# A change to a kernel

A Trainium2 kernel in raw Bass. Each change is traced through the code before it is run; then its result is given, and at the end why.

## The inputs

The reference program's inputs, by name, type and shape:

~~~text
L0_attn_hidden_states: float32 [16, 256, 128]
L0_attn_Wq: float32 [128, 128]
L0_attn_Wk: float32 [128, 128]
L0_attn_Wv: float32 [128, 128]
L0_attn_conv_q: float32 [128, 4]
L0_attn_conv_k: float32 [128, 4]
L0_attn_conv_v: float32 [128, 4]
L0_attn_Wb: float32 [4, 128]
L0_attn_Wmix: float32 [4, 128]
L0_attn_norm_w: float32 [32]
L0_attn_Wo: float32 [128, 128]
L0_ffn_Wq: float32 [128, 128]
L0_ffn_bq: float32 [128]
L0_ffn_Wk: float32 [128, 128]
L0_ffn_bk: float32 [128]
L0_ffn_Wv: float32 [128, 128]
L0_ffn_bv: float32 [128]
L0_ffn_Wo: float32 [128, 128]
L0_ffn_bo: float32 [128]
L0_ffn_gW: float32 [128, 8]
L0_ffn_gb: float32 [8]
L0_ffn_W1: float32 [8, 128, 256]
L0_ffn_b1: float32 [8, 256]
L0_ffn_W2: float32 [8, 256, 128]
L0_ffn_b2: float32 [8, 128]
L0_ffn_ln1_g: float32 [128]
L0_ffn_ln1_b: float32 [128]
L0_ffn_ln2_g: float32 [128]
L0_ffn_ln2_b: float32 [128]
L1_attn_w_in: float32 [128, 512]
L1_attn_conv_w: float32 [256, 1, 4]
L1_attn_conv_b: float32 [256]
L1_attn_w_B: float32 [256, 16]
L1_attn_w_C: float32 [16, 256]
L1_attn_w_out: float32 [256, 128]
L1_ffn_Wg: float32 [8, 128]
L1_ffn_W1: float32 [8, 256, 128]
L1_ffn_W2: float32 [8, 128, 256]
L1_ffn_W3: float32 [8, 256, 128]
L2_attn_w1: float32 [128, 128]
L2_attn_w2: float32 [128, 128]
L2_attn_v: float32 [128, 1]
L2_ffn_centroids: float32 [8, 128]
L2_ffn_ln_g: float32 [128]
L2_ffn_ln_b: float32 [128]
L2_ffn_w1: float32 [8, 128, 512]
L2_ffn_b1: float32 [8, 512]
L2_ffn_w2: float32 [8, 512, 128]
L2_ffn_b2: float32 [8, 128]
L3_attn_pos_embed: float32 [4, 256, 128]
L3_attn_W_Q: float32 [16, 128, 64]
L3_attn_b_Q: float32 [16, 64]
L3_attn_W_K: float32 [16, 128, 64]
L3_attn_b_K: float32 [16, 64]
L3_attn_W_V: float32 [16, 128, 64]
L3_attn_b_V: float32 [16, 64]
L3_attn_W_O: float32 [16, 64, 128]
L3_attn_b_O: float32 [128]
L3_ffn_gate_w: float32 [6, 128]
L3_ffn_gate_b: float32 [6]
L3_ffn_ew1: float32 [6, 128, 128]
L3_ffn_ew2: float32 [6, 128, 128]
L3_ffn_ew3: float32 [6, 128, 128]
L3_ffn_fc1: float32 [128, 128]
L3_ffn_fc2: float32 [128, 128]
L3_ffn_fc3: float32 [128, 128]
~~~

## The kernel

This version passes the check below. Parts that the changes do not touch are left out, as marked.

~~~python
from contextlib import ExitStack, contextmanager
import concourse.bass as bass
import numpy as np
from concourse import mybir
F32 = mybir.dt.float32
BF16 = mybir.dt.bfloat16
I32 = mybir.dt.int32
ALU = mybir.AluOpType
ACT = mybir.ActivationFunctionType
AX = mybir.AxisListType
P = 128
D = 128
BATCH = 16
SEQ = 256
# ... lines 15 to 17 left out
GT = GB * P
GRP = TOK // GT
# ... lines 20 to 37 left out
        self.engine, self.sem, self.count = engine, sem, 0
# ... lines 39 to 45 left out
    def sb(self, name, shape, dt=F32):
        return self.ctx.enter_context(self.nc.sbuf_tensor(name, shape, dt))
    def psum(self, name, shape, dt=F32):
        return self.ctx.enter_context(self.nc.psum_tensor(name, shape, dt))
def opening(nc, c, m, h, pairs):
    with phase(nc, ["filled", "cut", "zero", "same", "clear", "loaded_sp", "loaded_act"]) as (block, _, sems):
# ... lines 52 to 65 left out
        def _(pool):
# ... lines 67 to 84 left out
            for n in range(CPB):
                part = slice(n * CHUNK, (n + 1) * CHUNK)
# ... lines 87 to 102 left out
WINDOW = 16
# ... lines 104 to 120 left out
        self.xnt = mem.sb("xn_ch", [P, TOK])
# ... lines 122 to 137 left out
        mem = Memory(nc, ctx)
# ... lines 139 to 145 left out
        self.bias = mem.sb(name + "_bias", [P, GRP, GB])
# ... lines 147 to 294 left out
def norm_and_norm(nc, c, st, second, columns, cent, score, fetch, fetched, ready, ffn, ffn_fetched, landed):
    E = cent.shape[1]
    with ExitStack() as ctx:
        mem = Memory(nc, ctx)
# ... lines 299 to 302 left out
        bias = mem.sb("n2_bias", [P, GRP, GB])
# ... lines 304 to 434 left out
def experts(nc, c, st, name, src_ch, w_tok, n_exp, chunks, func, w1, w2, b1=None, w3=None, b2=None, residual=None, ready=(), spent=(),
# ... lines 436 to 441 left out
    with ExitStack() as ctx:
        mem = Memory(nc, ctx)
# ... lines 444 to 449 left out
        py = [mem.psum(f"{name}_py{k}", [P, GB, D]) for k in range(2)]
# ... lines 451 to 454 left out
        if choice:
            logits, gate_b = choice
            prob = mem.sb(name + "_prob", [P, BLK, n_exp])
# ... lines 458 to 468 left out
        with phase(nc, [name + "_" + n for n in names], GRP // G, spent=list(spent) + (first.sems + second.sems if closing else [])) as (block, i, sems):
# ... lines 470 to 480 left out
            def _(pe):
# ... lines 482 to 507 left out
                def bias(g):
# ... lines 509 to 578 left out
            def _(dve):
                def add(x):
# ... lines 581 to 587 left out
                    for j in range(GB):
                        y, now = py[x % 2][:, j, :], acc[:, g, j, :]
# ... lines 590 to 592 left out
                        if e == 0 and biased:
                            now = residual[:, g * GB + j, :]
# ... lines 595 to 684 left out
CHUNK = 32
HEADS = 4
HD = 32
CPB = P // CHUNK
# ... lines 689 to 705 left out
def project(nc, c, st, m, w3, taps, w_gates, fetch, fetched):
# ... lines 707 to 713 left out
    with ExitStack() as ctx:
        mem = Memory(nc, ctx)
# ... lines 716 to 718 left out
        xs = mem.sb("gp_x", [P, 2, GT])
# ... lines 720 to 729 left out
        with nc.allow_non_contiguous_dma(reason="128 biases, one to a partition"), phase(nc, names) as (block, _, sems):
# ... lines 731 to 733 left out
            def turn_of(t, n):
# ... lines 735 to 738 left out
            def _(pe):
# ... lines 740 to 755 left out
                def triangle(t):
# ... lines 757 to 759 left out
                    for g in range(SG):
                        cols = slice(t * GT + g * P, t * GT + (g + 1) * P)
# ... lines 762 to 778 left out
            def _(act):
# ... lines 780 to 783 left out
                def save_triangle(t):
# ... lines 785 to 787 left out
                    for j in range(2):
                        part = slice(j * CHUNK, (j + 1) * CHUNK)
# ... lines 790 to 806 left out
            def _(dve):
# ... lines 808 to 817 left out
                def save_triangle(t):
# ... lines 819 to 821 left out
                    for j in range(2, CPB):
                        part = slice(j * CHUNK, (j + 1) * CHUNK)
# ... lines 824 to 848 left out
            def _(pool):
                pool.memset(eps[:, :], 1e-6).then_inc(set_, 1)
                for t in range(CH + 1):
# ... lines 852 to 855 left out
                    if t >= 1:
                        for n in range(2):
                            pool.wait_ge(silu_ready, turn_of(t - 1, n))
# ... lines 859 to 872 left out
def recur(nc, c, st, m, w_o, norm_w, inv, eps, fetch, fetched):
    with ExitStack() as ctx:
        mem = Memory(nc, ctx)
# ... lines 876 to 887 left out
        px = mem.psum("gr_px", [P, SG, P])
        py = mem.psum("gr_py", [P, SG, P])
        pu = mem.psum("gr_pu", [P, SG, P])
        po = mem.psum("gr_po", [P, SG, P])
        ps = [mem.psum(f"gr_ps{n}", [P, SG, P]) for n in range(CPB)]
# ... lines 893 to 896 left out
        with phase(nc, names) as (block, _, sems):
# ... lines 898 to 918 left out
            def _(pe):
                def scores(t, first):
                    for g in range(SG):
                        for h, bank in ((first, px), (first + 1, py)):
                            part = slice(h * HD, (h + 1) * HD)
                            cols = block_cols(t, g)
                            ins = pe.matmul(bank[:, g, :], m.k_ch[part, cols], by_seq[part, g * CPB:(g + 1) * CPB, t, :], start=True, stop=True)
                    ins.then_inc(attn_ready, 1)
                def to_tokens(t):
# ... lines 928 to 930 left out
                    ins.then_inc(turn_ready, 1)
                def values(t):
                    pe.wait_ge(in_ready, 3 * t + 2)
                    pe.wait_ge(inv_loaded[t % 2], 16 * CPB * (t // 2 + 1))
                    for g in range(SG):
                        for h in range(HEADS):
                            part = slice(h * HD, (h + 1) * HD)
# ... lines 938 to 942 left out
                def keys(t):
                    for g in range(SG):
                        for h in range(HEADS):
                            part = slice(h * HD, (h + 1) * HD)
                            ins = pe.matmul(px[part, g, :], k_in[:, t % 2, g, part], inv[:, t % 2, h, g, :], start=True, stop=True)
                    ins.then_inc(wt_ready, 1)
                def from_state(t):
                    pe.wait_ge(state_saved, CPB * t)
                    pe.wait_ge(wt_saved, t + 1)
                    for g in range(SG):
                        for j in range(CPB):
                            cols = slice(g * P + j * CHUNK, g * P + (j + 1) * CHUNK)
# ... lines 955 to 969 left out
                def inside(t):
                    pe.wait_ge(u_saved, t + 1)
                    pe.wait_ge(attn_saved, HEADS * (t + 1))
                    for g in range(SG):
                        for h in range(HEADS):
                            part = slice(h * HD, (h + 1) * HD)
# ... lines 976 to 1021 left out
            def _(act):
                def save_tokens(t):
                    act.wait_ge(turn_ready, t + 1)
                    act.activation(k_tok[:, t % 2, :, :], px[:, :, :], ACT.Copy).then_inc(tok_saved, 1)
# ... lines 1026 to 1028 left out
                def save_keys(t):
                    act.wait_ge(wt_ready, t + 1)
                    act.activation(wt[:, :], px[:, :, :].rearrange("p g x -> p (g x)"), ACT.Copy).then_inc(wt_saved, 1)
# ... lines 1032 to 1034 left out
                def root(t):
                    act.wait_ge(power_sum, t + 1)
                    act.activation(power[:, t % 2, :], power[:, t % 2, :], ACT.Sqrt, bias=eps[:, 0:1]).then_inc(root_ready, 1)
# ... lines 1038 to 1060 left out
            def _(dve):
# ... lines 1062 to 1075 left out
                def take(t):
                    dve.wait_ge(o_ready, t + 1)
                    now = o[:, t % 2, :, :]
# ... lines 1079 to 1082 left out
                    dve.tensor_tensor(now, now, v_rest[:, t % 3, :, :], ALU.add).then_inc(mixed, 1)
# ... lines 1084 to 1154 left out
        self.wo = mem.sb("l0a_wo", [P, D])
# ... lines 1156 to 1158 left out
        self.bo = mem.sb("l0a_bo", [P, D])
# ... lines 1160 to 1171 left out
def layers01(nc, c, st, a, landed, band, gathered, scattered):
    E, F = 8, 256
    U = E * F // P
    with ExitStack() as ctx:
        mem = Memory(nc, ctx)
# ... lines 1177 to 1218 left out
        mem = Memory(nc, ctx)
# ... lines 1220 to 1249 left out
        mem = Memory(nc, ctx)
# ... lines 1251 to 1254 left out
        sent = nc.dram_tensor("l1x_sent", (TOK, D), F32, kind="Internal").ap()
        made = nc.dram_tensor("l1x_made", (TOK, D), F32, kind="Internal").ap()
        layer1(nc, c, st, (w_in, taps, conv_b, w_b, w_c, w_out), next_ready, (w1, w3, w2), ffn, next_ffn_fetched, score, sent, made, band,
               gathered, scattered, landed, [next_fetched, next_ffn_fetched])
def attention16(nc, c, st, m, h, inv, eps, at, fetched, count):
    HEADS, HD, ROW = 16, 8, 32
    QUADS = HEADS // 4
    SCALE = HD ** -0.5
    ALL = BATCH * QUADS
    PAIRS = 2 * ALL
# ... lines 1265 to 1268 left out
    def jobs(m):
# ... lines 1270 to 1291 left out
    with ExitStack() as ctx:
        mem = Memory(nc, ctx)
        wq, wk, wv, wo, bq, bk, bv, bo, v, peak = h.wq, h.wk, h.wv, h.wo, h.bq, h.bk, h.bv, h.bo, h.v, h.peak
        q = mem.sb("l0a_q", [P, 2, QUADS, SEQ])
        k = mem.sb("l0a_k", [P, 2, QUADS, SEQ])
        prob = mem.sb("l0a_prob", [P, 2, 4, 2, SEQ])
# ... lines 1298 to 1302 left out
        ps = [mem.psum(f"l0a_ps{n}", [P, 2, 2, SEQ]) for n in range(2)]
        pst = mem.psum("l0a_pst", [P, 2, 2, SEQ])
        px = mem.psum("l0a_px", [P, 2, SEQ])
# ... lines 1306 to 1309 left out
        with phase(nc, names, spent=[fetched]) as (block, _, sems):
            (scores_ready, max_ready, turned_scores_ready, exp_ready, px_ready, q_saved, px_free, pz_ready, pz_free,
             recip_ready, base_ready, tri_loaded, invert_step, inverted, tri_stored) = sems
# ... lines 1313 to 1349 left out
            def _(pe):
                pe.wait_ge(fetched, count)
                def scores(m):
                    here, there = [], []
                    if m < PAIRS:
                        b, s, heads = heads_of(m)
                        pe.wait_ge(px_free, x_turn["qk", m // 2] + 1)
                        if m >= 2:
                            pe.wait_ge(max_ready, m - 1)
# ... lines 1359 to 1361 left out
                    if 0 <= n < PAIRS:
                        b, s, heads = heads_of(n)
                        pe.wait_ge(px_free, x_turn["turn", n // 2] + 1)
                        if n >= 1:
                            pe.wait_ge(exp_ready, n)
                        there = [(t, j, g, k[ROW * g:ROW * g + ROW, b % 2, s, t * P:(t + 1) * P], q[ROW * g:ROW * g + ROW, b % 2, s, :])
                                 for t in range(2) for j, g in enumerate(heads)]
                    for i in range(4):
                        if here:
                            t, j, g, left, right = here[i]
                            ins = pe.matmul(ps[m % 2][:, j, t, :], left, right, start=True, stop=True)
                            if i == 3:
                                ins.then_inc(scores_ready, 1)
# ... lines 1375 to 1379 left out
                def qk(n):
                    if x_turn["qk", n]:
                        pe.wait_ge(px_free, x_turn["qk", n])
# ... lines 1383 to 1385 left out
                    pe.matmul(px[:, 1, :], wk[:, 4 * s:4 * s + 4, :], x, start=True, stop=True).then_inc(px_ready, 1)
                def turn(n):
                    pe.wait_ge(px_free, x_turn["turn", n])
                    pe.wait_ge(max_ready, 2 * n + 2)
# ... lines 1390 to 1393 left out
                def pv(n):
# ... lines 1395 to 1397 left out
                    pe.wait_ge(exp_ready, 2 * n + 2)
# ... lines 1399 to 1433 left out
            def _(act):
                act.wait_ge(fetched, count)
                def save_q(n):
                    act.wait_ge(px_ready, x_turn["qk", n] + 1)
# ... lines 1438 to 1440 left out
                    act.activation(q[:, (n // QUADS) % 2, s, :], px[:, 0, :], ACT.Identity, bias=bq[:, s:s + 1]).then_inc(q_saved, 1)
                def exp(n):
                    act.wait_ge(turned_scores_ready, n + 1)
                    if n // 2 >= 2:
                        act.wait_ge(pz_ready, z_turn["pv", n // 2 - 2] + 1)
                    pair = slice(2 * (n % 2), 2 * (n % 2) + 2)
                    act.activation(prob[:, (n // 2) % 2, pair, :, :].rearrange("p g t s -> p g (t s)"),
                                   pst[:, :, :, :].rearrange("p g t s -> p g (t s)"), ACT.Exp, scale=SCALE).then_inc(exp_ready, 1)
                def save_z(n):
                    act.wait_ge(pz_ready, z_turn["pv", n] + 1)
                    act.activation(z[:, n % 2, :], pz[:, 0, :], ACT.Copy).then_inc(pz_free, 1)
# ... lines 1452 to 1455 left out
                def save_flip(b):
                    act.wait_ge(pz_ready, z_turn["flip", b] + 1)
                    act.activation(zt[:, :], pz[:, 0, :], ACT.Identity, bias=bv[:, 0:1]).then_inc(pz_free, 1)
# ... lines 1459 to 1473 left out
            def _(dve):
                dve.wait_ge(fetched, count)
                link = Chain(dve, recip_ready)
                def save_k(n):
# ... lines 1478 to 1481 left out
                    dve.tensor_scalar(k[:, (n // QUADS) % 2, s, :], px[:, 1, :], bk[:, s:s + 1], None, ALU.add).then_inc(px_free, 1)
                def highest(m):
                    n = m // 2
                    dve.wait_ge(scores_ready, m + 1)
# ... lines 1486 to 1488 left out
                    dve.tensor_reduce(to, ps[m % 2][:, :, :, :], AX.X, ALU.max, negate=True).then_inc(max_ready, 1)
                def add_peak(n):
                    dve.wait_ge(px_ready, x_turn["turn", n] + 1)
                    mine = q[:, (n // QUADS) % 2, n % QUADS, :]
                    dve.tensor_tensor(mine, mine, px[:, 0, :], ALU.add).then_inc(px_free, 1)
# ... lines 1494 to 1532 left out
def layer1(nc, c, st, w, ready, w_ffn, fetch, fetched, score, sent, made, band, gathered, scattered, landed, spent):
# ... lines 1534 to 1537 left out
    E, T, ROUNDS, V = 8, 3, 12, 5
# ... lines 1539 to 1544 left out
    with ExitStack() as ctx:
        mem = Memory(nc, ctx)
# ... lines 1547 to 1573 left out
        part = mem.sb("l1c_part", [P, E])
# ... lines 1575 to 1583 left out
        what = mem.sb("l1x_what", [P, 2, BLK, GB, V], BF16)
# ... lines 1585 to 1600 left out
        py = mem.psum("l1x_py", [P, GB, D])
# ... lines 1602 to 1608 left out
        with phase(nc, names, spent=spent) as (block, _, sems):
# ... lines 1610 to 1670 left out
            def _(pe):
                pe.wait_ge(*ready)
                x_at = st.xnt[:, :].rearrange("p (s l) -> p s l", s=BATCH)
                def convolve(g, n, first=0, last=TAPS):
# ... lines 1675 to 1682 left out
                    if last == TAPS:
                        ins.then_inc(x_ready, 1)
                def project(g, n):
# ... lines 1686 to 1689 left out
                    pe.matmul(p_zo[:, :], w_in[:, CH + n, :], st.xnt[:, g * GT:(g + 1) * GT], start=True, stop=True).then_inc(z_ready, 1)
# ... lines 1691 to 1828 left out
            def _(act):
                act.wait_ge(*ready)
                def save_z(g, n):
                    act.wait_ge(z_ready, CH * g + n + 1)
                    if g >= 2:
                        act.wait_ge(yz_ready, CH * (g - 2) + n + 1)
                    act.activation(zs[:, g % 2, n, :], p_zo[:, :], ACT.Silu).then_inc(z_saved, 1)
                def activate(g, n):
                    act.wait_ge(x_ready, CH * g + n + 1)
                    if g >= 2:
                        act.wait_ge(b_ready, g - 1)
                    act.activation(xc[:, g % 2, n, :, :], p_x[:, :, :], ACT.Silu, bias=conv_b[:, n:n + 1]).then_inc(xc_ready, 1)
# ... lines 1841 to 1858 left out
                def weigh(e):
                    act.wait_ge(down_ready, e + 1)
                    if e >= 2:
                        act.wait_ge(scattered, 16 * GB * (e - 1))
                    act.wait_ge(found_ready, e + 1)
                    for j in range(GB):
                        ins = act.activation(y[:, e % 2, j, :], py[:, j, :], ACT.Copy, scale=weight[:, e, j:j + 1])
                    ins.then_inc(y_saved, 1)
                act.wait_ge(shifted, 1)
                act.activation(expo[:, :, :], expo[:, :, :], ACT.Exp).then_inc(exp_ready, 1)
# ... lines 1869 to 1893 left out
            def _(dve):
                dve.wait_ge(*ready)
                step = Chain(dve, choose_step)
                wide, spread, cols = [P, BLK, E, T], [P, E, BLK], [P, E, T + 1]
# ... lines 1898 to 1950 left out
                def find_ties():
# ... lines 1952 to 1954 left out
                    dve.tensor_reduce(part[:, :], chosen[:, :, :], AX.X, ALU.add).then_inc(part_ready, 1)
# ... lines 1956 to 1968 left out
                def weigh_chosen():
                    dve.wait_ge(exp_ready, 1)
# ... lines 1971 to 2071 left out
def layer2_mix_and_choose(nc, c, st, band, w1, w2, v, ready, scores, chosen, slot, second, src_tok, sent, made, n_exp, count, spent, early):
    KG = 4
# ... lines 2074 to 2086 left out
    T = WAYS - 1
# ... lines 2088 to 2091 left out
    with ExitStack() as ctx:
        mem = Memory(nc, ctx)
# ... lines 2094 to 2099 left out
        prob = mem.sb("l2_prob", [P, 2 * BATCH, WINDOW])
# ... lines 2101 to 2104 left out
        ps = [mem.psum(f"l2_ps{n}", [P, 2 * SEQ]) for n in range(2)]
# ... lines 2106 to 2121 left out
        part = mem.sb("l2c_part", [P, 1])
# ... lines 2123 to 2125 left out
        before = mem.sb("l2c_before", [P, BLK + 1])
# ... lines 2127 to 2157 left out
        with phase(nc, names, spent=spent) as (block, _, sems):
# ... lines 2159 to 2164 left out
            def _(sp):
                sp.wait_ge(*ready)
                sp.dma_start(made.rearrange("(b p) d -> p b d", p=P), st.xn[:, :, :]).then_inc(seeded, 16)
                def store(b, sem):
                    rows = band[b * SEQ * PITCH:(b + 1) * SEQ * PITCH]
                    dst = bass.AP(rows.tensor, rows.offset, [[PITCH + 1, P], [P * (PITCH + 1), 2], [1, WINDOW]])
                    sp.dma_start(dst, prob[:, 2 * b:2 * b + 2, :]).then_inc(sem, 16)
                def load(b):
                    rows = band[b * SEQ * PITCH:(b + 1) * SEQ * PITCH].rearrange("(n p w) -> p n w", p=P, w=PITCH)
                    if b >= 2 * SET:
                        sp.wait_ge(turn_ready, b - 2 * SET + 1)
# ... lines 2176 to 2194 left out
            def _(pe):
# ... lines 2196 to 2199 left out
                def project_again(b):
                    pe.matmul(pp[b % 2][:, 1, :], w1[:, :], st.xnt[:, b * SEQ:(b + 1) * SEQ], start=True, stop=True).then_inc(proj_ready, 1)
# ... lines 2202 to 2214 left out
                def turn_rows(b):
# ... lines 2216 to 2225 left out
                    ins.then_inc(turn_ready, 1)
                def weigh(b):
                    pe.wait_ge(turn_saved, b + 1)
                    if b == LATE:
                        pe.wait_ge(pq_saved, 2 * BATCH)
                    if b >= LATE + 2:
                        pe.wait_ge(out_saved, b - 1)
                    elif 1 <= b < LATE:
                        pe.wait_ge(out_saved, b)
                    for t in range(2):
                        for s in range(2):
                            ins = pe.matmul(out_in(b)[:, t * D:(t + 1) * D], turned[:, b % 2, 2 * t + s, :], st.xn[:, 2 * b + s, :],
                                            start=(s == 0), stop=(s == 1))
                    ins.then_inc(out_ready, 1)
# ... lines 2240 to 2245 left out
                def count_over(e, s):
# ... lines 2247 to 2251 left out
                    elif s == ROUNDS:
                        pe.wait_ge(part_ready, (ROUNDS + 1) * (e + 1))
                        pe.matmul(p_count[:, 0:1], c.ones[:, :], part[:, 0:1], start=True, stop=True).then_inc(count_ready, 1)
# ... lines 2255 to 2291 left out
            def _(act):
                def save(b):
                    act.wait_ge(proj_ready, b + 1)
                    if b >= 2:
                        act.wait_ge(sum_ready, BEATS * (b - 1))
                    act.activation(padded[:, b % 2, BEFORE:BEFORE + SEQ], pp[b % 2][:, 0, :], ACT.Copy).then_inc(pq_saved, 1)
                    act.activation(q[:, b % 2, :], pp[b % 2][:, 1, :], ACT.Copy).then_inc(pq_saved, 1)
                def save_rows(b):
                    act.wait_ge(turn_ready, b + 1)
# ... lines 2301 to 2309 left out
                def open_weights(g):
                    act.wait_ge(shifted, g + 1)
                    act.activation(weights(g), weights(g), ACT.Exp).then_inc(exp_ready, 1)
                act.wait_ge(zero_set, 1)
                save(0)
                for m in range(BATCH + LAG + 1):
                    if m < BATCH:
                        for n in range(CHUNKS):
                            act.wait_ge(sum_ready, BEATS * m + SUMMED[n])
                            part = th[:, m % 2, n * KG:(n + 1) * KG, :]
                            act.activation(part, part, ACT.Tanh).then_inc(tanh_ready, 1)
# ... lines 2321 to 2337 left out
            def _(pool):
# ... lines 2339 to 2355 left out
                for b in range(BLK):
                    pool.indirect_dma_start(sent[:, :], bass.IndirectOffsetOnAxis(slot[:, b:b + 1], 0), src_tok[:, b, :], None)\
# ... lines 2358 to 2360 left out
            def _(dve):
                link = Chain(dve, dve_step)
                def add(b, k):
# ... lines 2364 to 2369 left out
                    windows = bass.AP(one.tensor, one.offset, [one.ap[0], [1, wide], [1, SEQ]])
                    dve.tensor_tensor(th[:, b % 2, first:first + wide, :], windows, q[:, b % 2, :].unsqueeze(1).to_broadcast([P, wide, SEQ]),
                                      ALU.add).then_inc(sum_ready, 1)
                def save_scores(b):
# ... lines 2374 to 2376 left out
                    dve.tensor_copy(score[:, b % 2, :], ps[b % 2][:, 0:SEQ]).then_inc(score_saved, 1)
# ... lines 2378 to 2382 left out
                def share(g):
                    spread = [P, 2 * (FIRSTS[g + 1] - FIRSTS[g]), WINDOW]
                    dve.wait_ge(exp_ready, g + 1)
# ... lines 2386 to 2402 left out
                def count_front(e, s):
# ... lines 2404 to 2410 left out
                    elif s == ROUNDS:
# ... lines 2412 to 2415 left out
                        dve.tensor_reduce(part[:, 0:1], got, AX.X, ALU.add).then_inc(part_ready, 1)
# ... lines 2417 to 2430 left out
                def count_back(e, s):
                    if s < ROUNDS:
                        dve.wait_ge(count_ready, (ROUNDS + 1) * e + s + 1)
                        step(dve.tensor_scalar(over[:, :], p_count[:, 0:T], count - 0.5, None, ALU.is_ge, ALU.add, accum_out=kept[:, :]))
# ... lines 2435 to 2489 left out
def layers23(nc, c, st, a, out, landed, band, returned):
    E, F = 8, 512
    U = E * F // P
    sent = nc.dram_tensor("l2x_sent", (TOK, ROW), F32, kind="Internal").ap()
    made = nc.dram_tensor("l2x_made", (TOK, D), F32, kind="Internal").ap()
    with ExitStack() as ctx:
        mem = Memory(nc, ctx)
# ... lines 2497 to 2504 left out
        with ExitStack() as inner:
# ... lines 2506 to 2518 left out
            bias = a["L2_ffn_b2"]
            ffn = [(w1[:, :, :], a["L2_ffn_w1"]), (w2[:, :, :], a["L2_ffn_w2"]), (b1[:, :], a["L2_ffn_b1"]),
                   (b2[:, :, :], bass.AP(bias.tensor, bias.offset, [[0, P], [D, E], [1, D]]))]
# ... lines 2522 to 2524 left out
        NEXT, HEADS, HD = 6, 16, 64
        PAIRS = HEADS // 2
        mem = Memory(nc, ctx)
# ... lines 2528 to 2532 left out
        next_fetched, next_ffn_fetched = (ctx.enter_context(nc.semaphore("l3_" + n)) for n in ("fetched", "ffn_fetched"))
        with ExitStack() as inner:
            mem = Memory(nc, inner)
            wq = mem.sb("l3_wq", [P, PAIRS, P])
            wk = mem.sb("l3_wk", [P, PAIRS, P])
            wv = mem.sb("l3_wv", [P, HEADS * HD])
            wo = mem.sb("l3_wo", [P, PAIRS, D])
            bq = mem.sb("l3_bq", [P, PAIRS])
            bk = mem.sb("l3_bk", [P, PAIRS])
            bv = mem.sb("l3_bv", [P, PAIRS])
            bo = mem.sb("l3_bo", [P, D])
            next_fetch = [(gw[:, :], a["L3_ffn_gate_w"]), (gb[:, :], a["L3_ffn_gate_b"]),
                          (wq[:, :, :], a["L3_attn_W_Q"]), (wk[:, :, :], a["L3_attn_W_K"]), (wv[:, :], a["L3_attn_W_V"]),
                          (wo[:, :, :], a["L3_attn_W_O"]), (bq[:, :], a["L3_attn_b_Q"]), (bk[:, :], a["L3_attn_b_K"]),
                          (bv[:, :], a["L3_attn_b_V"]), (bo[:, :], a["L3_attn_b_O"])]
            ready = (next_fetched, 16 * len(next_fetch))
            routed_experts(nc, c, st, sent, made, E, F // P, w1, w2, b1, b2, columns, (ffn_fetched, 16 * len(ffn)), [ffn_fetched], returned, arrived, early)
            layer_norm(nc, c, "norm3", st.x, None, st.xnt, combined=st, fetch=next_fetch, fetched=next_fetched,
                       router=(gw, logits, "p b e -> p b e"), ready=(ready,), spent=arrived, landed=arrived)
            fetch = [(next_w1[:, 0:NEXT, :], a["L3_ffn_ew1"]), (next_w3[:, 0:NEXT, :], a["L3_ffn_ew3"]),
                     (next_w2[:, 0:NEXT, :], a["L3_ffn_ew2"]), (next_w1[:, NEXT, :], a["L3_ffn_fc1"]),
                     (next_w3[:, NEXT, :], a["L3_ffn_fc2"]), (next_w2[:, NEXT, :], a["L3_ffn_fc3"])]
            layer3_attention(nc, c, st, (wq, wk, wv, wo, bq, bk, bv, bo), ready, fetch, next_ffn_fetched, [next_fetched],
                             logits, gb, w_tok, w1)
        experts(nc, c, st, "l3e", st.xnt, w_tok, NEXT + 1, 1, ACT.Silu, next_w1, next_w2, w3=next_w3,
                ready=((next_ffn_fetched, 16 * len(fetch)),), spent=[next_ffn_fetched], out=out)
def layer3_attention(nc, c, st, w, ready, fetch, fetched, spent, logits, gate_b, w_tok, spare):
    HEADS, HD = 16, 64
    PAIRS = HEADS // 2
# ... lines 2562 to 2575 stand in the diff
    by_dve = [sum(j[0] != "v" for j in order[:n]) for n in range(len(order) + 1)]
    with ExitStack() as ctx:
# ... lines 2578 to 2584 stand in the diff
        prob = mem.sb("l3_prob", [P, 4, 2, 3 * P])
        turned = mem.sb("l3_prob_t", [P, 2, 2, 3 * P])
        neg_max = mem.sb("l3_neg_max", [P, 4, 2, 2])
        total = mem.sb("l3_total", [P, 4, 2, 2])
        E = logits.shape[2]
        small = mem.sb("l3r_small", [P, BLK])
        spare = spare.rearrange("p u c -> p (u c)")
        N = BLK * E
        chance, rank = (spare[:, n * N:(n + 1) * N].rearrange("p (b e) -> p b e", e=E) for n in range(2))
        beats = spare[:, 2 * N:(2 + E) * N].rearrange("p (b e f) -> p b e f", e=E, f=E)
        z = st.g[:, :, :].rearrange("p (n m s) d -> p n m (s d)", n=2, m=PAIRS)
        ps = [mem.psum(f"l3_ps{n}", [P, 2, 512]) for n in range(2)]
# ... lines 2597 to 2628 stand in the diff
                def job(what, b, n):
                    m = turn_of[what, b, n]
                    if by_act[m]:
                        pe.wait_ge(job_saved, by_act[m])
                    if by_dve[m]:
# ... lines 2634 to 2646 stand in the diff
                    if what == "v":
                        t, half = n % 2, n // 2
                        ins = pe.matmul(px[:, :], x[:, t * P:(t + 1) * P], wv[:, half * HALF:(half + 1) * HALF],
                                        start=True, stop=True)
                    ins.then_inc(job_ready, 1)
                def scores(m):
                    b, n = m // PAIRS, m % PAIRS
                    done = turn_of["qk", b, n] + 1
                    pe.wait_ge(job_saved, by_act[done])
                    pe.wait_ge(k_saved, by_dve[done])
                    if m >= 2:
                        pe.wait_ge(exp_ready, 4 * (m - 1))
                    both = [(ps[m % 2][:, h, :], q[h * HD:(h + 1) * HD, b % 2, n, :], k[h * HD:(h + 1) * HD, b % 2, n, :])
# ... lines 2660 to 2664 left out
                    ins.then_inc(scores_ready, 1)
                def turn(m):
                    pe.wait_ge(prob_ready, 2 * m + 2)
                    if m >= 1:
                        pe.wait_ge(turned_saved, m)
                    for h in range(2):
                        for j in range(3):
                            ins = pe.transpose(pt[:, h, j * P:(j + 1) * P], prob[:, m % 4, h, j * P:(j + 1) * P], c.ident[:, :])
                    ins.then_inc(turn_ready, 1)
                def weigh(m):
                    b, n = m // PAIRS, m % PAIRS
                    if n % 4 == 0:
                        pe.wait_ge(job_saved, by_act[turn_of["v", b, 2 * (n // 4) + 1] + 1])
                    if m >= 1:
                        pe.wait_ge(z_saved, m)
                    pe.wait_ge(turned_saved, m + 1)
                    both = [(pz[h * HD:(h + 1) * HD, :], slice((2 * n + h) * HD, (2 * n + h + 1) * HD), turned[:, m % 2, h, :])
                            for h in range(2)]
                    for out, cols, pr in both:
                        pe.matmul(out[:, 0:SEQ], v[:, b % 2, 0, cols], pr[:, 0:SEQ], start=True, stop=False, skip_group_check=True)
                    for out, cols, pr in both:
                        ins = pe.matmul(out[:, P:SEQ], v[:, b % 2, 1, cols], pr[:, SEQ:], start=False, stop=True,
                                        skip_group_check=True)
                    ins.then_inc(z_ready, 1)
                for m in range(SLOTS):
                    now = jobs.get(m, [])
                    if m == 0:
                        job(*now[0])
# ... lines 2693 to 2706 stand in the diff
                act.wait_ge(bias_ready, 1)
# ... lines 2708 to 2713 stand in the diff
                           .then_inc(job_saved, 1)
                    else:
                        t, half = n % 2, n // 2
# ... lines 2717 to 2750 stand in the diff
                        act.activation(chance[:, :, :], chance[:, :, :], ACT.Exp, scale=-1.0).then_inc(chance_ready, 1)
            @block.vector
            def _(dve):
                dve.wait_ge(*ready)
                dve.tensor_scalar(bq8[:, :], bq[:, :], 1 / 8, None, ALU.mult).then_inc(bias_ready, 1)
                def save(what, b, n):
                    if what != "v":
                        dve.wait_ge(job_ready, turn_of[what, b, n] + 1)
# ... lines 2759 to 2770 stand in the diff
                        rest = [P, BLK, E - e - 1]
                        ins = dve.tensor_tensor(beats[:, :, e + 1:, e], chance[:, :, e:e + 1].to_broadcast(rest), chance[:, :, e + 1:], ALU.is_ge)
                    if e:
                        rest = [P, BLK, e]
                        ins = dve.tensor_tensor(beats[:, :, :e, e], chance[:, :, e:e + 1].to_broadcast(rest), chance[:, :, :e], ALU.is_gt)
                    step(ins)
                def choose(m):
                    if m == 3:
                        wide = [P, BLK, E]
                        dve.memset(w_tok[:, :, E:], 1.0)
# ... lines 2781 to 2802 left out
                for m in range(SLOTS):
                    now = jobs.get(m, [])
                    if m == 0:
                        save(*now[0])
                        now = now[1:]
                    if m < ALL:
                        dve.wait_ge(scores_ready, m + 1)
                        diag = ps[m % 2][:, :, :].rearrange("p h (j n) -> p h j n", n=P)[:, :, 0:3:2, :]
                        future = c.future[:, :].unsqueeze(1).unsqueeze(1).to_broadcast([P, 2, 2, P])
                        dve.tensor_tensor(diag, diag, future, ALU.add).then_inc(masked, 1)
                        dve.wait_ge(masked, m + 1)
                        dve.tensor_reduce(neg_max[:, m % 4, :, 0:1], ps[m % 2][:, :, 0:P], AX.X, ALU.max, negate=True)\
# ... lines 2815 to 2822 stand in the diff
                        sums = total[:, n % 4, :, :].rearrange("p a b -> p (a b)")
                        dve.reciprocal(sums, sums).then_inc(recip_ready, 1)
                    if 2 <= m < ALL + 2:
                        n = m - 2
                        dve.wait_ge(turn_ready, n + 1)
# ... lines 2828 to 2838 stand in the diff
        later = mem.sb("l2x_rows", [P, (E - EARLY_ROWS) * GB, ROW])
        xt = mem.sb("l2x_xt", [P, 2, GT])
        hidden = mem.sb("l2x_hidden", [P, 2, chunks, GT])
        y = mem.sb("l2x_y", [P, 2, GB, D])
        inner = ctx.enter_context(ExitStack())
        pt = [inner.enter_context(nc.psum_tensor(f"l2x_pt{n}", [P, GB, P], F32)) for n in range(2)]
        ph = [inner.enter_context(nc.psum_tensor(f"l2x_ph{n}", [P, GT], F32)) for n in range(2)]
        py = [inner.enter_context(nc.psum_tensor(f"l2x_py{n}", [P, GB, D], F32)) for n in range(2)]
        loads = [f"l2x_loaded{e}" for e in range(EARLY_ROWS, E)]
# ... lines 2848 to 2850 left out
        with phase(nc, loads + names, spent=spent + early) as (block, _, sems):
            loaded, (turned, xt_saved, h_ready, hidden_ready, y_ready, y_saved) = early + sems[:len(loads)], sems[len(loads):]
            @block.sync
            def _(sp):
                for e in range(EARLY_ROWS, E):
                    part = sent[e * GT:(e + 1) * GT, :].rearrange("(b p) d -> p b d", p=P)
                    sp.dma_start(rows(e), part).then_inc(loaded[e], 16)
                for there in returned:
                    sp.wait_ge(there, 16 * BLK // 2)
                for g in range(GRP):
                    part = made[g * GT:(g + 1) * GT, :].rearrange("(b p) d -> p b d", p=P)
                    sp.dma_start(st.g[:, g * GB:(g + 1) * GB, :], part).then_inc(arrived[g], 16)
            @block.gpsimd
            def _(pool):
                for e in range(E):
                    pool.wait_ge(y_saved, e + 1)
                    for j in range(GB):
                        token = rows(e)[:, j, D:D + 1].bitcast(I32)
                        pool.indirect_dma_start(made[:, :], bass.IndirectOffsetOnAxis(token, 0), y[:, e % 2, j, :], None, compute_op=ALU.add)\
# ... lines 2870 to 2908 left out
            def _(act):
                load_table(act, c, ACT.Gelu_apprx_tanh)
                act.wait_ge(*ready)
                for u in range(E * chunks):
# ... lines 2913 to 2916 left out
                    act.activation(hidden[:, e % 2, f, :], ph[u % 2][:, :], ACT.Gelu_apprx_tanh, bias=b1[:, u:u + 1])\
# ... lines 2918 to 2937 left out
SG = BATCH // CPB
def gated_stack(nc, a, out):
    with ExitStack() as ctx:
        mem = Memory(nc, ctx)
        c, st = Constants(mem), State(mem)
# ... lines 2943 to 2963 left out
def layout(i):
# ... lines 2965 to 2992 left out
    for n in ("bo", "gb", "ln1_g", "ln1_b", "ln2_g", "ln2_b"):
# ... lines 2994 to 3019 left out
def kernel(**inputs):
# ... lines 3021 to 3024 left out
    for name, array in layout({k: np.asarray(v) for k, v in inputs.items()}).items():
# ... lines 3026 to 3032 left out
~~~

## The check

Each version is built for the chip and then run in the instruction-level simulator with its race detector on. The run must end, and the outputs must be finite and agree with the reference within bounds. A version can fail by a data race, a semaphore race, a deadlock, NaN or inf, wrong values, a read of memory that it has not written, or a refusal by the build. The simulator fills memory that was never written with NaN and refuses most reads of bytes that still belong to an earlier tile.

## Change 1, to the kernel above

~~~diff
--- before.py
+++ after.py
@@ -2562,14 +2562,18 @@
     HALF = HEADS * HD // 2
     NB = 16
     ALL = NB * PAIRS
-    PLAN = [("qk", n, n - 2) for n in range(PAIRS)] + [("v", n, n - 2) for n in range(4)] + [("out", 0, PAIRS + 4)]
+    PLAN = [("qk", n, n - 2) for n in range(PAIRS)] + [("v", n, n - 2) for n in range(4)] + [("out", n, PAIRS + 3 + 2 * n) for n in range(2)]
     jobs = {}
     for b in range(NB):
         for what, n, at in PLAN:
             if b == 0:
                 at = n + 1 if what == "v" else max(at, 0)
+            if b == NB - 1 and what == "out":
+                at = PAIRS + 3
             jobs.setdefault(b * PAIRS + at, []).append((what, b, n))
     last = max(jobs) + 1
+    for t in jobs:
+        jobs[t].sort(key=lambda j: (t > 0 and j[0] == "qk", j[0] != "qk"))
     order = [job for t in sorted(jobs) for job in jobs[t]]
     turn_of = {job: n for n, job in enumerate(order)}
     by_act = [sum(j[0] != "out" for j in order[:n]) for n in range(len(order) + 1)]
@@ -2578,7 +2582,6 @@
         mem = Memory(nc, ctx)
         wq, wk, wv, wo, bq, bk, bv, bo = w
         bq8 = mem.sb("l3_bq8", [P, PAIRS])
-        xs = mem.sb("l3_x", [P, 2, SEQ])
         q = mem.sb("l3_q", [P, 2, PAIRS, SEQ])
         k = mem.sb("l3_k", [P, 2, PAIRS, SEQ])
         v = mem.sb("l3_v", [P, 2, 2, HEADS * HD])
@@ -2597,32 +2600,26 @@
         pt = mem.psum("l3_pt", [P, 2, 512])
         pz = mem.psum("l3_pz", [P, 512])
         px = mem.psum("l3_px", [P, 512])
-        names = ["l3_" + n for n in ("bias_ready", "x_ready", "job_ready", "job_saved", "k_saved", "scores_ready", "masked", "max_ready", "exp_ready",
+        names = ["l3_" + n for n in ("bias_ready", "job_ready", "job_saved", "k_saved", "scores_ready", "masked", "max_ready", "exp_ready",
                                      "recip_ready", "prob_ready", "turn_ready", "turned_saved", "z_ready", "z_saved", "logits_ready", "chance_ready",
                                      "choose_step")]
         with phase(nc, names, BATCH // NB, spent=spent) as (block, i, sems):
-            (bias_ready, x_ready, job_ready, job_saved, k_saved, scores_ready, masked, max_ready, exp_ready, recip_ready, prob_ready, turn_ready,
+            (bias_ready, job_ready, job_saved, k_saved, scores_ready, masked, max_ready, exp_ready, recip_ready, prob_ready, turn_ready,
              turned_saved, z_ready, z_saved, logits_ready, chance_ready, choose_step) = sems
-            SLOTS = max(ALL + 4, last)
+            SLOTS = max(ALL + 3, last)
+            def inputs(b):
+                return st.xnt[:, b * SEQ:(b + 1) * SEQ]
             @block.sync
             def _(sp):
                 for to, what in fetch:
                     sp.dma_start(to, what).then_inc(fetched, 16)
             @block.gpsimd
             def _(pool):
-                def copy_x(b):
-                    if b >= 2:
-                        pool.wait_ge(job_ready, turn_of["qk", b - 2, PAIRS - 1] + 1)
-                    pool.tensor_copy(xs[:, b % 2, :], st.xnt[:, bass.ds(i * (NB * SEQ) + b * SEQ, SEQ)]).then_inc(x_ready, 1)
-                for b in range(2):
-                    copy_x(b)
                 for m in range(ALL):
                     pool.wait_ge(recip_ready, m + 1)
                     near, far = prob[:, m % 4, :, 0:P], prob[:, m % 4, :, P:]
                     pool.tensor_tensor(near, near, total[:, m % 4, :, 0:1].to_broadcast([P, 2, P]), ALU.mult).then_inc(prob_ready, 1)
                     pool.tensor_tensor(far, far, total[:, m % 4, :, 1:2].to_broadcast([P, 2, 2 * P]), ALU.mult).then_inc(prob_ready, 1)
-                    if m % PAIRS == PAIRS - 1 and m // PAIRS + 2 < NB:
-                        copy_x(m // PAIRS + 2)
             @block.tensor
             def _(pe):
                 pe.wait_ge(*ready)
@@ -2634,13 +2631,10 @@
                         pe.wait_ge(k_saved, by_dve[m])
                     if what == "out":
                         pe.wait_ge(z_saved, PAIRS * (b + 1))
-                        for t in range(2):
-                            for g in range(PAIRS):
-                                ins = pe.matmul(px[:, t * P:(t + 1) * P], z[:, b % 2, g, t * P:(t + 1) * P], wo[:, g, :],
-                                                start=(g == 0), stop=(g == PAIRS - 1))
-                    else:
-                        pe.wait_ge(x_ready, b + 1)
-                        x = xs[:, b % 2, :]
+                        for g in range(PAIRS):
+                            ins = pe.matmul(px[:, 0:P], z[:, b % 2, g, n * P:(n + 1) * P], wo[:, g, :],
+                                            start=(g == 0), stop=(g == PAIRS - 1))
+                    x = inputs(b)
                     if what == "qk":
                         pe.matmul(px[:, 0:SEQ], wq[:, n, :], x, start=True, stop=True)
                         ins = pe.matmul(px[:, SEQ:], wk[:, n, :], x, start=True, stop=True)
@@ -2693,14 +2687,16 @@
                         now = now[1:]
                     if m < ALL:
                         scores(m)
-                    for j in now[0:1]:
-                        job(*j)
+                    if 0 <= m - 3 < ALL:
+                        weigh(m - 3)
+                    for j in now:
+                        if j[0] != "qk":
+                            job(*j)
                     if 0 <= m - 2 < ALL:
                         turn(m - 2)
-                    if 0 <= m - 3 < ALL:
-                        weigh(m - 3)
-                    for j in now[1:]:
-                        job(*j)
+                    for j in now:
+                        if j[0] == "qk":
+                            job(*j)
             @block.scalar
             def _(act):
                 load_table(act, c, ACT.Exp)
@@ -2708,6 +2704,7 @@
                 def save(what, b, n):
                     act.wait_ge(job_ready, turn_of[what, b, n] + 1)
                     if what == "qk":
+                        act.wait_ge(k_saved, by_dve[turn_of[what, b, n] + 1])
                         if b >= 2:
                             act.wait_ge(scores_ready, PAIRS * (b - 2) + n + 1)
                         act.activation(q[:, b % 2, n, :], px[:, 0:SEQ], ACT.Identity, bias=bq8[:, n:n + 1], scale=1 / 8)\
@@ -2717,34 +2714,37 @@
                         if b >= 2:
                             act.wait_ge(z_ready, PAIRS * (b - 1))
                         act.activation(v[:, b % 2, t, half * HALF:(half + 1) * HALF], px[:, :], ACT.Copy).then_inc(job_saved, 1)
-                def exp(m):
-                    act.wait_ge(max_ready, 2 * m + 2)
+                def exp(m, h, part):
+                    act.wait_ge(max_ready, 2 * m + 1 + part)
                     if m >= 4:
                         act.wait_ge(turn_ready, m - 3)
-                    for h in range(2):
-                        for t, cols in ((0, slice(0, P)), (1, slice(P, 3 * P))):
-                            act.activation(prob[:, m % 4, h, cols], ps[m % 2][:, h, cols], ACT.Exp, bias=neg_max[:, m % 4, h, t:t + 1],
-                                           accum_out=total[:, m % 4, h, t:t + 1]).then_inc(exp_ready, 1)
+                    cols = slice(P, 3 * P) if part else slice(0, P)
+                    act.activation(prob[:, m % 4, h, cols], ps[m % 2][:, h, cols], ACT.Exp, bias=neg_max[:, m % 4, h, part:part + 1],
+                                   accum_out=total[:, m % 4, h, part:part + 1]).then_inc(exp_ready, 1)
                 def save_z(g):
                     b, n = g // PAIRS, g % PAIRS
                     act.wait_ge(z_ready, g + 1)
                     if b >= 2 and n == 0:
-                        act.wait_ge(job_ready, turn_of["out", b - 2, 0] + 1)
+                        act.wait_ge(job_ready, turn_of["out", b - 2, 1] + 1)
                     act.activation(z[:, b % 2, n, :], pz[:, 0:SEQ], ACT.Identity, bias=bv[:, n:n + 1]).then_inc(z_saved, 1)
                 for m in range(SLOTS):
                     now = jobs.get(m, [])
                     if m == 0:
                         save(*now[0])
                         now = now[1:]
-                    for j in now[0:1]:
-                        if j[0] != "out":
+                    if 0 <= m - 3 < ALL:
+                        save_z(m - 3)
+                    if m < ALL:
+                        exp(m, 0, 0)
+                    for j in now:
+                        if j[0] == "v":
                             save(*j)
                     if m < ALL:
-                        exp(m)
-                    if 0 <= m - 3 < ALL:
-                        save_z(m - 3)
-                    for j in now[1:]:
-                        if j[0] != "out":
+                        exp(m, 1, 0)
+                        exp(m, 0, 1)
+                        exp(m, 1, 1)
+                    for j in now:
+                        if j[0] == "qk":
                             save(*j)
                     if m == 4:
                         act.wait_ge(logits_ready, 1)
@@ -2759,12 +2759,9 @@
                     if what == "qk":
                         if b >= 2:
                             dve.wait_ge(scores_ready, PAIRS * (b - 2) + n + 1)
-                        dve.wait_ge(job_saved, by_act[turn_of[what, b, n] + 1])
                         dve.tensor_scalar(k[:, b % 2, n, :], px[:, SEQ:], bk[:, n:n + 1], None, ALU.add).then_inc(k_saved, 1)
                     if what == "out":
-                        dve.tensor_tensor(st.s[:, bass.ds(i * (2 * NB) + 2 * b, 2), :],
-                                          px[:, 0:2 * P].rearrange("p (a b) -> p a b", a=2),
-                                          bo[:, :].unsqueeze(1).to_broadcast([P, 2, D]), ALU.add).then_inc(k_saved, 1)
+                        dve.tensor_tensor(st.s[:, 2 * b + n, :], px[:, 0:P], bo[:, :], ALU.add).then_inc(k_saved, 1)
                 step = Chain(dve, choose_step)
                 def compare(e):
                     if e + 1 < E:
@@ -2815,8 +2812,6 @@
                            .then_inc(max_ready, 1)
                         dve.tensor_reduce(neg_max[:, m % 4, :, 1:2], ps[m % 2][:, :, P:3 * P], AX.X, ALU.max, negate=True)\
                            .then_inc(max_ready, 1)
-                    for j in now[0:1]:
-                        save(*j)
                     if 1 <= m <= ALL:
                         n = m - 1
                         dve.wait_ge(exp_ready, 4 * n + 4)
@@ -2828,11 +2823,13 @@
                         if n >= 2:
                             dve.wait_ge(z_ready, n - 1)
                         dve.tensor_copy(turned[:, n % 2, :, :], pt[:, :, 0:3 * P]).then_inc(turned_saved, 1)
-                    for j in now[1:2]:
-                        save(*j)
-                    for j in now[2:]:
-                        save(*j)
+                    for j in now:
+                        if j[0] == "out":
+                            save(*j)
                     choose(m)
+                    for j in now:
+                        if j[0] == "qk":
+                            save(*j)
 def routed_experts(nc, c, st, sent, made, E, chunks, w1, w2, b1, b2_rows, columns, ready, spent, returned, arrived, early):
     with ExitStack() as ctx:
         mem = Memory(nc, ctx)
~~~

### Trace

1. Hunks in order.
- `PLAN`: "out" becomes two jobs per batch at slots 8b+11 and 8b+13 (batch 15: both at 131); each slot is sorted non-"qk" first, except slot 0.
- `xs` and `x_ready` go, `SLOTS` changes, `inputs(b)` slices `st.xnt`.
- Pool loses `copy_x` and its `job_ready` wait.
- PE: "out" writes `px[:, 0:P]`; new order is scores, weigh, non-qk jobs, turn, qk jobs.
- ACT: the qk save waits on `k_saved`; `exp` is split in four; `save_z` waits on out job 1; new order.
- DVE: the `job_saved` wait goes; "out" writes one block of `st.s`; out saves precede `choose`, qk saves follow it.

2. Constants. PAIRS = 8, ALL = 128, `BATCH // NB` = 1, so the dropped `i` term was 0. `max(jobs)` = 131, `last` = 132, `SLOTS` = max(131, 132) = 132. Slots 0..131 cover `weigh(127)` at slot 130 and both last out jobs.

3. Does `order` match PE issue? Batch 0: qk0, qk1, qk2 at slot 0, qk3..qk7 at slots 1..5, v0..v3 at slots 1..4. Batch b ≥ 1: qk n at 8b−2+n, v n at 8b−2+n (up to 8b+1). Out jobs of batch b−1 stand at 8b+3 and 8b+5. Slot 0 issues qk0, then qk1, qk2. Other slots issue non-qk before qk, and the sort key `t > 0 and j[0] == "qk"` lists them the same way. Slot 131 holds out0, out1 in stable order. ACT saves v then qk, and DVE saves out then qk, so `by_act` and `by_dve` count in the order of the increments.

4. The `px` bank. Can two engines touch it together? Every job waits `job_saved >= by_act[m]` and `k_saved >= by_dve[m]`, so all earlier saves have completed before PE writes. For a qk job both DVE (`px[:, SEQ:]`) and ACT (`px[:, 0:SEQ]`) read the one bank. The Trainium skill, "PSUM — Partial Sum Buffer", states that two engines on one bank and quadrant collide, reads against reads included. The order is now reversed: ACT waits `k_saved >= by_dve[turn + 1]`, a count that includes this job. For turn 0 that is 1, met by DVE's first save, which waits only on `job_ready >= 1`. For v only ACT reads, for out only DVE. The pair stays serialised.

5. The `ps` banks. `ps[m % 2]` is [P, 2, 512] fp32, one 2 KiB bank per h. DVE issues mask, reduce A over `[:, :, 0:P]` (`max_ready` → 2m+1) and reduce B over `[:, :, P:3 * P]` (`max_ready` → 2m+2). Both reduces read both banks on all 128 partitions. The old `exp` waited `max_ready >= 2 * m + 2`. The new line is `act.wait_ge(max_ready, 2 * m + 1 + part)`, so `exp(m, 0, 0)` waits only for 2m+1. Does another wait order it after reduce B?
- m = 0: ACT has waited on `bias_ready`, `job_ready >= 1` and `k_saved >= 1`, all raised before DVE's slot-0 reduces. `exp(0, 0, 0)` is released at `max_ready` = 1 and reads `ps[0][:, 0, 0:128]`, while reduce B reads columns 128..383 of the same bank.
- m = 64: `save_z(61)` waits `z_ready >= 62`. `weigh(61)` waits `turned_saved >= 62`, raised in DVE's slot 63, and `z_saved >= 61`. `turn_ready >= 61` is older still. None of these follows reduce B of slot 64.
- m = 127: the same, with wait value 255 against reduce B's 256.
The columns are disjoint, but the same page reports the error for a ScalarE read with a VectorE read at disjoint columns of one bank and quadrant. `exp(m, 1, 0)` has the same wait. In a slot with a v job it follows `job_ready` of that job, which also does not depend on reduce B. The ACT read and the DVE read of one bank are unordered from slot 0 on: a PSUM bank conflict.

6. Data for those exps. `neg_max[..., 0:1]` comes from reduce A, and the mask precedes it through `masked`, so the values read are written. Four `exp_ready` increments per m remain, matching `4 * n + 4` and `4 * (m - 1)`.

7. Deadlock before that point? Slot 0: PE qk0; DVE save; ACT save; `scores(0)` waits both counts at 1; DVE mask and reduces; ACT exps. PE qk1 needs counts 1 and 1. DVE saves it after `choose(0)`, ACT follows, then qk2. Slot 1: `scores(1)` needs qk1 saved; v0 needs `by_act` = 3, reached in ACT's slot 0; qk3 needs the v0 save, which ACT issues after `exp(1, 0, 0)`. DVE's `exp_ready >= 4` is met from slot 0. No cycle.

8. Middle slot 11 (out(0,0), qk(1,5)). `weigh(8)` needs `z_saved >= 8` from ACT slot 10 and `turned_saved >= 9` from DVE slot 10. Out needs `z_saved >= 8`. `turn(9)` needs `prob_ready >= 20`, which follows DVE's slot-10 reciprocal. DVE copies after `turn(9)`, saves out, and PE's qk then proceeds. Each wait points backwards. Slot 131: `z_saved >= 128` comes from `save_z(127)` in slot 130; out1 waits for DVE's save of out0. The body of `choose` is left out.

9. `save_z` reuse of `z`. For g = 16 (slot 19) it waits on out(0,1), issued at slot 13. The out jobs of batch 0 read `z[:, 0]` and both precede that count. For batch 14, out at slots 123 and 125 reads `z[:, 0]`, which is not rewritten afterwards. Closed by that wait.

10. Reuse of `v`, `q`, `k`. The v save for b = 2 at slot 14 waits `z_ready >= 8`; `weigh(7)` ran at slot 10. `weigh(8)` at slot 11 needs v(1,1) from slot 7, and `weigh(12)` needs v(1,3) from slot 9. The `scores_ready` waits for `q` and `k` are unchanged.

11. New operands. `st.xnt` is an fp32 SBUF tensor; slices [128, 256] and [128, 128] are legal matmul operands, and `project_again` uses the same slice form. It is written by the preceding `layer_norm` phase, whose body is left out; no printed line of this phase writes it, so the removed `x_ready` waits guarded only `xs`. The out group is 8 matmuls with `start=(g == 0)` into 128 columns. The DVE add has one PSUM input and shapes [128, 128]; `2 * b + n` runs 0..31. SBUF use shrinks.

12. Weighing. Counts, slots and shapes hold, and no cycle appears in steps 7 and 8. The one fault is step 5: `exp(m, 0, 0)` and `exp(m, 1, 0)` are released one increment early and have no ordering against reduce B on the same banks, in every slot and first at m = 0. The doubt is whether the race detector treats two reads at disjoint columns as a conflict; the new `k_saved` wait shows the kernel otherwise keeps such pairs apart. The forecast is a data race by PSUM bank conflict.

Verdict before the run: it fails with a data race (chance of passing: 27 in 100).

### Result

The version failed with a data race.

~~~text
PsumBankConflict: PSUM bank conflict (core 0): Activation READ(l3_ps0) and the earlier DVE READ(l3_ps0) both use PSUM bank 0, partitions 0-31, and nothing orders them: the earlier instruction is DVE instruction #2400 and engine Activation is only synchronized with DVE instructions through #2399.
Prior Instruction I-25425 : DVE TensorReduce out=[dt.float32@l3_neg_max_set+1:[[16, 128], [2, 2]]] in=[dt.float32@l3_ps0_set+128:[[1024, 128], [512, 2], [1, 256]]] op=AluOpType.max axis=AxisListType.X negate=True  update:S[l3_max_ready]++1
Current Instruction I-22947 : ACT Activation wait:S[l3_max_ready]>=1 out=[dt.float32@l3_prob_set:[[3072, 128], [1, 128]], dt.float32@l3_total_set:[[16, 128], [1, 1]]] in=[dt.float32@l3_ps0_set:[[1024, 128], [1, 128]], dt.float32@l3_neg_max_set:[[16, 128], [1, 1]], 1, 0] func=ActivationFunctionType.Exp  update:S[l3_exp_ready]++1
~~~

## Trying a fix

Step 5 found this. The earlier instruction, DVE #2400, is reduce B of slot 0 on `l3_ps0`; Activation, synchronized through #2399, is `exp(0, 0, 0)` at `l3_max_ready` >= 1. Both part-0 calls must wait for 2m+2, so the wait itself is mended.

~~~diff
--- before.py
+++ after.py
@@ -2716,5 +2716,5 @@
                         act.activation(v[:, b % 2, t, half * HALF:(half + 1) * HALF], px[:, :], ACT.Copy).then_inc(job_saved, 1)
                 def exp(m, h, part):
-                    act.wait_ge(max_ready, 2 * m + 1 + part)
+                    act.wait_ge(max_ready, 2 * m + 2)
                     if m >= 4:
                         act.wait_ge(turn_ready, m - 3)
~~~

Every `exp` now follows both reduces of its slot, so ACT and DVE no longer meet on a `ps` bank. DVE issues those reduces ahead of its slot's saves, and they need only `scores(m)`, so no cycle comes from the stronger wait. The split into four calls and the new job order stay. The remaining risk is the left-out body of `choose`, which now precedes the DVE qk save: a wait there on `chance_ready` in slot 4 would deadlock. Chance of passing: 86 in 100.

The patched version passed the check.

The run confirms the forecast; the patched version was not run on a chip. The patch cures the fault, in `exp(m, 1, 0)` too, and gives up the overlap of the part-0 exps with reduce B; a v save, which ACT issues behind `exp(m, 0, 0)`, now follows reduce B of its slot too. "DVE issues those reduces ahead of its slot's saves" fails in slot 0, where `save(*now[0])` comes first; it needs only `job_ready`. The risk named in `choose` was a guess at left-out lines; no deadlock showed.

## Why change 1 failed

The deciding rule is in the Trainium skill, "PSUM — Partial Sum Buffer": two engines on one bank and quadrant collide, read against read and at disjoint columns included. A chip would be harmed if the two overlap: the skill reports status 1004 and mostly wrong data for colliding readers; this kernel on a chip is not run. Before the change, one wait for both reduces stood ahead of all four activations.

The trace in hindsight. The forecast of the trace was right, and step 5 decided it. The result settles the doubt of step 12: the race detector treats an ACT read and a DVE read at disjoint columns of one bank as a conflict. The patched version keeps the reordering, the four `exp` calls, the `k_saved` wait and the direct `st.xnt` reads, which supports steps 3, 4 and 7 to 11 in the simulator. Step 8 left the body of `choose` open, and step 11 rested on the left-out `layer_norm`. The later slots and `exp(m, 1, 0)` of step 5 are not shown by the message.

To carry over. When a change lowers a wait so that one engine starts reading part of a PSUM tile earlier, list every instruction of other engines still touching that bank after the new count. Reads by two engines at disjoint columns of one bank and quadrant still need an order.
